# A change to a kernel

A Trainium2 kernel in raw Bass. Each change is traced through the code before it is run; then its result is given, and at the end why.

## The inputs

The reference program's inputs, by name, type and shape:

~~~text
L0_attn_hidden_states: float32 [1, 2048, 128]
L0_attn_Wq: float32 [128, 128]
L0_attn_bq: float32 [128]
L0_attn_Wk: float32 [128, 128]
L0_attn_bk: float32 [128]
L0_attn_Wv: float32 [128, 128]
L0_attn_bv: float32 [128]
L0_ffn_Wg: float32 [8, 128, 128]
L0_ffn_Wu: float32 [8, 128, 128]
L0_ffn_Wd: float32 [8, 128, 128]
L0_ffn_Wr: float32 [128, 8]
L0_ffn_temperature: float32 [1]
L0_c: float32 [1, 128]
L0_wmod: float32 [128, 768]
~~~

## The kernel

This version passes the check below. Parts that the changes do not touch are left out, as marked.

~~~python
from contextlib import ExitStack
import numpy as np
import concourse.bass as bass
from concourse import mybir
F32 = mybir.dt.float32
BF16 = mybir.dt.bfloat16
ACT = mybir.ActivationFunctionType
ALU = mybir.AluOpType
AX_X = mybir.AxisListType.X
P = 128
D = 128
S = 2048
H = 16
HD = D // H
NT = S // P
BANK = 512
NB = S // BANK
TPB = BANK // P
E = 8
EI = 128
EPS = 1e-5
SCALE = 1.0 / float(np.sqrt(np.float32(HD)))
SPLITS = 3
BLOCK = HD * SPLITS
# ... lines 25 to 31 stand in the diff
RING = 3
PSLOTS = 4
MOPS = 4
def previous(k):
    return k - RING if k >= RING else {0: -2, 1: -1, 2: -3}[k]
def adaln_block(nc, x, wq, bq, wk, bk, wv, bv, wg, wu, wd, wr, temp, c, wmod, cos_t, sin_t, ident, tri, out):
    with ExitStack() as ctx:
        def sb(name, shape, dt=F32):
            return ctx.enter_context(nc.sbuf_tensor(name, shape, dt))
        def sem(name):
            return ctx.enter_context(nc.semaphore(name))
        split_dram = nc.dram_tensor("qk_split_scratch", [2, D, SPLITS, S], BF16).ap()
# ... lines 44 to 50 stand in the diff
        ones_row = sb("ones_row", [1, P])
        wmod_sb = sb("wmod_sb", [P, 6 * D])
        cs = sb("cs", [P, 8])
        silu_b = sb("silu_b", [P, P])
        mod = sb("mod", [P, 6])
        gate_raw = sb("gate_raw", [P, 2, D])
        gate_sgn = sb("gate_sgn", [P, 2, D])
        gate_abs = sb("gate_abs", [P, 2, D])
        gate = sb("gate", [P, 2, D])
        wg_sb = sb("wg_sb", [P, E, EI])
        wu_sb = sb("wu_sb", [P, E, EI])
        wd_sb = sb("wd_sb", [P, E, D])
        wr_sb = sb("wr_sb", [P, E])
        temp_sb = sb("temp_sb", [P, 2])
        tri_sb = sb("tri_sb", [P, E, E])
        stats = sb("stats", [P, NT, 6])
        mv = sb("mv", [P, NT, 2])
        var_e = sb("var_e", [P, NT])
        mhalf = sb("mhalf", [P, NT])
        rstd = sb("rstd", [P, NT])
        z_sb = sb("z_sb", [P, NT, D])
        hT = sb("hT", [P, S])
        v_sb = sb("v_sb", [P, NT, D])
        parts = sb("parts", [P, 2, SPLITS, S], BF16)
# ... lines 75 to 80 left out
        m_part = sb("m_part", [P, 2, NT, NB])
# ... lines 82 to 85 left out
        cx = sb("cx", [P, BANK])
        rsum = sb("rsum", [P, TPB, NB])
        ctx_sb = sb("ctx_sb", [P, NT, D])
        cos_sb, sin_sb = probs[:, 0, :], probs[:, 1, :]
        qk_f = probs[:, 2, :]
        qk_t = probs[:, 3, :]
        rt = sb("rt", [P, 14, NT * E])
        cmp = sb("cmp", [P, 2, NT * E * E])
        rs2 = sb("rs2", [P, 8, NT])
        sg = [probs[:, 0, i * BANK:(i + 1) * BANK] for i in range(2)]
# ... lines 96 to 102 stand in the diff
        mod_in = sem("mod_in")
        t_in = sem("t_in")
        f_in = sem("f_in")
# ... lines 106 to 113 stand in the diff
        zT = sem("zT")
        hT_ok = sem("hT_ok")
        w_rot = sem("w_rot")
        col_mm = sem("col_mm")
# ... lines 118 to 124 stand in the diff
        rope = sem("rope")
        part1 = sem("part1")
        rest1 = sem("rest1")
        part2 = sem("part2")
        part3 = sem("part3")
# ... lines 130 to 135 stand in the diff
        m_full = sem("m_full")
        m_done = sem("m_done")
        pv_done = sem("pv_done")
        m_ready = sem("m_ready")
        mT_mm = sem("mT_mm")
        mT_ok = sem("mT_ok")
        cx_ok = sem("cx_ok")
# ... lines 143 to 149 stand in the diff
        zT2 = sem("zT2")
        hT2_ok = sem("hT2_ok")
        log_mm = sem("log_mm")
        sig_in = sem("sig_in")
# ... lines 154 to 160 stand in the diff
        down_mm = sem("down_mm")
        comb_ok = sem("comb_ok")
        y_ok = sem("y_ok")
# ... lines 164 to 168 left out
        def operand_rows(sp, dst_q, dst_k, b, h, done):
            h8 = h * HD
            qs = split_dram[0, bass.ds(h8, HD)] if not isinstance(h, int) else split_dram[0, h8:h8 + HD]
            ks = split_dram[1, bass.ds(h8, HD)] if not isinstance(h, int) else split_dram[1, h8:h8 + HD]
            for i in range(SPLITS):
                rows = slice(i * BLOCK, (i + 1) * BLOCK)
                sp.dma_start(dst_q[rows, b, :],
                             qs[:, i:i + 1, :].broadcast_to([HD, SPLITS, S])).then_inc(done, 16)
                sp.dma_start(dst_k[rows, b, :], ks.rearrange("d j n -> (d j) n")).then_inc(done, 16)
        SET = 2 * SPLITS * 16
        @block.sync
# ... lines 180 to 186 stand in the diff
            sp.dma_start(wu_sb[:], wu.rearrange("e d i -> d e i")).then_inc(f_in, 16)
            sp.dma_start(wd_sb[:], wd.rearrange("e i d -> i e d")).then_inc(f_in, 16)
# ... lines 189 to 200 stand in the diff
            operand_rows(sp, e_q, e_k, 0, 0, sete[0])
            def shift_rows(h, b):
                sp.wait_ge(mT_ok, h + 1)
                sp.dma_start(e_q[SHIFT_ROW:SHIFT_ROW + SPLITS, b, :].rearrange("i (t p) -> i t p", p=P),
                             mT[:]).then_inc(shift[b], 16)
            shift_rows(0, 0)
            def pair(p, first=False, last=False):
                if not last:
                    sp.wait_ge(m_done, (2 * p + 1) * NT * NB)
                    operand_rows(sp, m_q, m_k, 0, 2 * p + 2, setm[0])
                if not first:
                    sp.wait_ge(pv_done, 2 * p * NT)
                operand_rows(sp, e_q, e_k, 1, 2 * p + 1, sete[1])
                shift_rows(2 * p + 1, 1)
                if not last:
                    sp.wait_ge(m_done, (2 * p + 2) * NT * NB)
                    operand_rows(sp, m_q, m_k, 1, 2 * p + 3, setm[1])
                    sp.wait_ge(pv_done, (2 * p + 1) * NT)
                    operand_rows(sp, e_q, e_k, 0, 2 * p + 2, sete[0])
                    shift_rows(2 * p + 2, 0)
            pair(0, first=True)
            with sp.Fori(1, H // 2 - 1) as p:
                pair(p)
            pair(H // 2 - 1, last=True)
            sp.wait_ge(out_ok, NB)
            for i in range(NB):
                t = slice(i * TPB, (i + 1) * TPB)
                sp.dma_start(out[0].rearrange("(t p) d -> p t d", p=P)[:, t, :], o_sb[:, t, :]).then_inc(y_ok, 16)
            sp.wait_ge(y_ok, 16 * NB)
        @block.gpsimd
# ... lines 231 to 239 stand in the diff
                    (m_split[:], 0.0), (v_head[:], 0.0), (v_head[:, :, :, HD:HD + 1], 1.0)]
# ... lines 241 to 247 stand in the diff
                    if not first:
                        pool.wait_ge(pv_done, (h - 1) * NT)
                    src = v_sb[:, :, h * HD:(h + 1) * HD] if isinstance(h, int) else v_sb[:, :, bass.ds(h * HD, HD)]
                    nc.gpsimd.tensor_copy(v_head[:, b, :, 0:HD], src).then_inc(vh_ok, 1)
            pair(0, first=True)
# ... lines 253 to 289 stand in the diff
            act.wait_ge(part3, 2 * NB)
            shift_copy(0)
# ... lines 292 to 298 stand in the diff
                        act.wait_ge(shift[1 - b], 16 * (p + 1))
                        nc.scalar.copy(mT[:], ps[0:SPLITS * NT, AUX, 0:P // 2].bitcast(BF16)).then_inc(mT_ok, 1)
                    if not first or k >= PSLOTS:
                        act.wait_ge(pv_done, step - PSLOTS + 1)
                    for j in range(NB):
                        q = 4 * k + j
                        act.wait_ge(s_full, p * PAIR * NB + q + 1)
                        nc.scalar.activation(probs[:, k % PSLOTS, j * BANK:(j + 1) * BANK],
                                             ps[:, EB + q % RING, :], ACT.Exp, scale=SCALE).then_inc(p_done, 1)
                    if k % NT == 0 and not (first and k == 0):
# ... lines 309 to 312 left out
                        nc.scalar.copy(cx[:], ps[:, ACC, :]).then_inc(cx_ok, 1)
            pair(0, first=True)
            with act.Fori(1, H // 2 - 1) as p:
                pair(p)
            pair(H // 2 - 1, last=True)
# ... lines 318 to 337 stand in the diff
            def link(ins):
                count[0] += 1
# ... lines 340 to 407 stand in the diff
                dve.wait_ge(dch, base + h * MOPS + n + 1)
            def max_step(m, b, k, before=0):
                for j in range(NB):
                    dve.wait_ge(m_full, m * NB + j + 1)
                    nc.vector.tensor_reduce(m_part[:, b, k % NT, j:j + 1], ps[:, MB + (NB * before + j) % RING, :],
                                            AX_X, ALU.max).then_inc(m_done, 1)
            def max_head(h, b, first=False):
                dve.wait_ge(m_done, (h + 1) * NT * NB)
                if not first:
                    dve.wait_ge(mT_mm, h)
                chain(nc.vector.tensor_reduce(m_neg[:], m_part[:, b], AX_X, ALU.max, negate=True), h, 0)
                chain(nc.vector.tensor_copy(m_split[:, 0:NT], m_neg[:]), h, 1)
                chain(nc.vector.tensor_tensor(m_rest[:], m_neg[:], m_split[:, 0:NT], ALU.subtract), h, 2)
                chain(nc.vector.tensor_copy(m_split[:, NT:2 * NT], m_rest[:]), h, 3)
                nc.vector.tensor_tensor(m_split[:, 2 * NT:3 * NT], m_rest[:], m_split[:, NT:2 * NT],
                                        ALU.subtract).then_inc(m_ready, 1)
# ... lines 424 to 431 stand in the diff
                                        ALU.mult).then_inc(ctx_ok, 1)
            dve.wait_ge(pad_ok, 9)
            for m in range(PRO):
                max_step(m, m // NT, m, m)
                if m == NT - 1:
                    max_head(0, 0, first=True)
            def pair(p, first=False, last=False):
                for k in range(PAIR):
                    m = k + PRO
                    if not last or m < PAIR:
                        max_step(p * PAIR + m, (m // NT) % 2, m, k)
                        if m % NT == NT - 1:
                            max_head(2 * p + m // NT, (m // NT) % 2)
                    if k % NT == 2 and not (first and k == 2):
                        normalise(2 * p + k // NT - 1)
            pair(0, first=True)
            with dve.Fori(1, H // 2 - 1) as p:
                pair(p)
            pair(H // 2 - 1, last=True)
# ... lines 451 to 477 stand in the diff
            link(nc.vector.reciprocal(rt[:, 3], rt[:, 2]))
            lower = float(0.5 - np.log(4.0 / 3.0))
            center = float(1.0 / np.e)
            link(nc.vector.tensor_scalar(rt[:, 0], rt[:, 3], -center, None, ALU.add))
            link(nc.vector.tensor_scalar(rt[:, 1], rt[:, 0], -1.0, None, ALU.mult))
            nc.vector.tensor_tensor(rt[:, 4], rt[:, 0], rt[:, 1], ALU.max).then_inc(wexp_in, 1)
            link(nc.vector.tensor_scalar(rt[:, 7], rt[:, 3], lower, None, ALU.is_ge))
            link(nc.vector.tensor_scalar(rt[:, 8], rt[:, 3], 0.5, None, ALU.is_le))
            link(nc.vector.tensor_tensor(rt[:, 7], rt[:, 7], rt[:, 8], ALU.mult))
            dve.wait_ge(wexp, 2)
            link(nc.vector.tensor_tensor(rt[:, 9], rt[:, 5], rt[:, 7], ALU.mult))
            link(nc.vector.tensor_reduce(rs2[:, 0], te(9), AX_X, ALU.add))
            link(nc.vector.tensor_scalar(rs2[:, 1], rs2[:, 0], 1e-8, None, ALU.is_lt))
            link(nc.vector.tensor_scalar(rs2[:, 2], rs2[:, 1], -1.0, 1.0, ALU.mult, ALU.add))
            mine = te(6).unsqueeze(3).broadcast_to([P, NT, E, E])
            other = te(6).unsqueeze(2).broadcast_to([P, NT, E, E])
            cm = [cmp[:, i].rearrange("p (t a b) -> p t a b", a=E, b=E) for i in range(2)]
            link(nc.vector.tensor_tensor(cm[0], other, mine, ALU.is_gt))
            link(nc.vector.tensor_tensor(cm[1], other, mine, ALU.is_equal))
            link(nc.vector.tensor_tensor(cm[1], cm[1], tri_sb[:].unsqueeze(1).broadcast_to([P, NT, E, E]), ALU.mult))
            link(nc.vector.tensor_tensor(cmp[:, 0], cmp[:, 0], cmp[:, 1], ALU.add))
            link(nc.vector.tensor_reduce(rt[:, 10], cmp[:, 0].rearrange("p (t b) -> p t b", b=E), AX_X, ALU.add))
            link(nc.vector.tensor_scalar(rt[:, 11], rt[:, 10], 2.0, None, ALU.is_lt))
            link(nc.vector.tensor_tensor(rt[:, 11], rt[:, 11], rt[:, 6], ALU.mult))
            link(nc.vector.tensor_reduce(rs2[:, 3], te(11), AX_X, ALU.add))
            link(nc.vector.tensor_scalar(rs2[:, 3], rs2[:, 3], 1e-8, None, ALU.max))
            link(nc.vector.reciprocal(rs2[:, 4], rs2[:, 3]))
            link(nc.vector.tensor_tensor(te(11), te(11), wide(rs2[:, 4]), ALU.mult))
            link(nc.vector.tensor_tensor(te(11), te(11), wide(rs2[:, 1]), ALU.mult))
            link(nc.vector.tensor_tensor(te(9), te(9), wide(rs2[:, 2]), ALU.mult))
            link(nc.vector.tensor_tensor(rt[:, 9], rt[:, 9], rt[:, 11], ALU.add))
            link(nc.vector.tensor_reduce(rs2[:, 5], te(9), AX_X, ALU.add))
            link(nc.vector.tensor_scalar(rs2[:, 5], rs2[:, 5], 1e-8, None, ALU.max))
            link(nc.vector.reciprocal(rs2[:, 6], rs2[:, 5]))
            link(nc.vector.tensor_tensor(te(12), te(9), wide(rs2[:, 6]), ALU.mult))
            def combine(n):
                dve.wait_ge(down_mm, n + 1)
                if n >= 1:
                    dve.wait_ge(comb_ok, TPB * n)
                e, tb = n % E, n // E
                for c in range(TPB):
                    t = tb * TPB + c
                    src = ps[:, 4 + n % 2, c * D:(c + 1) * D]
                    wt = te(12)[:, t, e:e + 1]
                    if e == 0:
                        last = nc.vector.tensor_scalar(y_sb[:, t, :], src, wt, None, ALU.mult)
                    else:
                        last = nc.vector.scalar_tensor_tensor(y_sb[:, t, :], src, wt, y_sb[:, t, :], ALU.mult, ALU.add)
                    last.then_inc(comb_ok, 1)
                if e == E - 1:
                    dve.wait_ge(comb_ok, TPB * (n + 1))
                    t = slice(tb * TPB, (tb + 1) * TPB)
# ... lines 530 to 542 stand in the diff
            mm = nc.tensor.matmul
            pe.wait_ge(id_in, 16)
# ... lines 545 to 583 stand in the diff
                mm(ps[:, MB + n % RING, :], m_q[0:SCORE_ROWS, b, k * P:(k + 1) * P],
                   m_k[0:SCORE_ROWS, b, j * BANK:(j + 1) * BANK], start=True, stop=True).then_inc(m_full, 1)
            def shift_transpose(h, read=True):
# ... lines 587 to 589 left out
                nc.tensor.transpose(ps[:, AUX, 0:P // 2].bitcast(BF16), m_split[:], id_b[:]).then_inc(mT_mm, 1)
            def sums_transpose(h):
                pe.wait_ge(cx_ok, h + 1)
                pe.wait_ge(mT_ok, h + 2)
                for c in range(TPB):
                    last = nc.tensor.transpose(ps[:, AUX, c * P:(c + 1) * P], cx[:, c * P:(c + 1) * P], id_f[:])
                last.then_inc(cxT, 1)
# ... lines 597 to 610 stand in the diff
                kt = k % NT
                pe.wait_ge(p_done, (step + 1) * NB)
                for j in range(NB):
                    last = mm(ps[32 * j:32 * j + 32, ACC, :], v_head[:, b, kt, :],
                              probs[:, k % PSLOTS, j * BANK:(j + 1) * BANK], start=(kt == 0), stop=(kt == NT - 1))
                last.then_inc(pv_done, 1)
            def pair(p, first=False, last=False):
                for k in range(PAIR):
                    m = k + PRO
# ... lines 620 to 623 left out
                    do_max = not last or m < PAIR
                    if do_max and m % NT == 0:
                        pe.wait_ge(setm[(m // NT) % 2], SET * (p + m // PAIR + 1))
                    for j in range(NB):
                        q = NB * k + j
                        if not first or q >= RING:
                            pe.wait_ge(p_done, p * PAIR * NB + previous(q) + 1)
                        mm(ps[:, EB + q % RING, :], e_k[:, b, (k % NT) * P:(k % NT + 1) * P],
                           e_q[:, b, j * BANK:(j + 1) * BANK], start=True, stop=True).then_inc(s_full, 1)
                        if do_max:
                            score((m // NT) % 2, m % NT, j, q, (p * PAIR + PRO) * NB + previous(q) + 1)
                    if k == 0:
                        if not first:
                            values(p * PAIR - 1, PAIR - 1)
                    else:
                        if (k - 1) % NT == 0:
                            pe.wait_ge(vh_ok, 2 * p + b + 1)
                            if not first or b == 1:
                                pe.wait_ge(cx_ok, 2 * p + b)
# ... lines 643 to 649 stand in the diff
                pair(p)
            pair(H // 2 - 1, last=True)
            values(H * NT - 1, PAIR - 1)
            pe.wait_ge(cx_ok, H)
            pe.wait_ge(ctx_ok, H - 1)
# ... lines 655 to 669 stand in the diff
                    pe.wait_ge(comb_ok, TPB * (n - 1))
                for cc in range(TPB):
# ... lines 672 to 685 stand in the diff
def tables():
    pos = np.arange(S, dtype=np.float32)
    inv = np.power(10000.0, -2.0 * np.arange(HD // 2) / HD).astype(np.float32)
# ... lines 689 to 691 left out
    before = np.tril(np.ones((E, E), np.float32), -1)
    return {"cos": cos_t, "sin": sin_t, "ident": np.eye(P, dtype=np.float32),
            "tri": np.broadcast_to(before, (P, E, E)).copy()}
def kernel(**inputs):
# ... lines 696 to 702 left out
    args.append(nc.dram_tensor("out_0_dram", (1, S, D), F32, kind="ExternalOutput").ap())
# ... lines 704 to 706 left out
~~~

## The check

Each version is built for the chip and then run in the instruction-level simulator with its race detector on. The run must end, and the outputs must be finite and agree with the reference within bounds. A version can fail by a data race, a semaphore race, a deadlock, NaN or inf, wrong values, a read of memory that it has not written, or a refusal by the build. The simulator fills memory that was never written with NaN and refuses most reads of bytes that still belong to an earlier tile.

## Change 1, to the kernel above

~~~diff
--- before.py
+++ after.py
@@ -25,7 +25,7 @@
 ROWS = BLOCK * SPLITS
 SHIFT_ROW = 96
 SCORE_ROWS = SHIFT_ROW
-LEAD = 4
+LEAD = 3
 PRO = NT + LEAD
 PAIR = 2 * NT
 EB, MB, ACC, AUX = 0, 3, 6, 7
@@ -44,7 +44,8 @@
         ps = ctx.enter_context(nc.psum_tensor("ps", [P, 8, BANK], F32))
         x_sb = sb("x_sb", [P, NT, D])
         w_sb = sb("w_sb", [P, 5, D])
-        b_row = sb("b_row", [1, 5, D])
+        b_row = sb("b_row", [1, 4, D])
+        bv_all = sb("bv_all", [P, D])
         b_col = sb("b_col", [P, 4])
         id_f = sb("id_f", [P, P])
         id_b = sb("id_b", [P, P], BF16)
@@ -96,7 +97,7 @@
         hh = [probs[:, 1, i * BANK:(i + 1) * BANK] for i in range(2)]
         y_sb = probs[:, 2, :].rearrange("p (t d) -> p t d", d=D)
         o_sb = probs[:, 3, :].rearrange("p (t d) -> p t d", d=D)
-        x_in = sem("x_in")
+        x_in = [sem(f"x_in{n}") for n in range(NB)]
         w_in = sem("w_in")
         b_in = sem("b_in")
         c_in = sem("c_in")
@@ -106,8 +107,8 @@
         id_in = sem("id_in")
         ones = sem("ones")
         dch = sem("dch")
-        ach = sem("ach")
-        pch = sem("pch")
+        id_ok = sem("id_ok")
+        rsum_ok = sem("rsum_ok")
         stat_ok = sem("stat_ok")
         rstd_ok = sem("rstd_ok")
         z_ok = sem("z_ok")
@@ -118,7 +119,6 @@
         col_ok = sem("col_ok")
         mod_mm = sem("mod_mm")
         mod_ok = sem("mod_ok")
-        gate_mm = sem("gate_mm")
         silu_ok = sem("silu_ok")
         e1 = sem("e1")
         proj = sem("proj")
@@ -130,6 +130,8 @@
         split_out = sem("split_out")
         vproj = sem("vproj")
         v_ok = sem("v_ok")
+        bv_in = sem("bv_in")
+        vb_ok = sem("vb_ok")
         pad_ok = sem("pad_ok")
         s_full = sem("s_full")
         p_done = sem("p_done")
@@ -143,7 +145,6 @@
         cxT = sem("cxT")
         ctx_ok = sem("ctx_ok")
         vh_ok = sem("vh_ok")
-        x1_ok = sem("x1_ok")
         stat2_ok = sem("stat2_ok")
         rstd2_ok = sem("rstd2_ok")
         z2_ok = sem("z2_ok")
@@ -154,7 +155,6 @@
         sig_e = sem("sig_e")
         wexp_in = sem("wexp_in")
         wexp = sem("wexp")
-        route_ok = sem("route_ok")
         gu_mm = sem("gu_mm")
         silu_done = sem("silu_done")
         h_ok = sem("h_ok")
@@ -180,7 +180,7 @@
         def _(sp):
             for i in range(4):
                 t = slice(i * TPB, (i + 1) * TPB)
-                sp.dma_start(x_sb[:, t, :], x[0].rearrange("(t p) d -> p t d", p=P)[:, t, :]).then_inc(x_in, 16)
+                sp.dma_start(x_sb[:, t, :], x[0].rearrange("(t p) d -> p t d", p=P)[:, t, :]).then_inc(x_in[i], 16)
             sp.dma_start(cos_sb, cos_t).then_inc(t_in, 16)
             sp.dma_start(sin_sb, sin_t).then_inc(t_in, 16)
             sp.dma_start(wg_sb[:], wg.rearrange("e d i -> d e i")).then_inc(f_in, 16)
@@ -189,12 +189,13 @@
             sp.dma_start(wr_sb[:], wr).then_inc(f_in, 16)
             sp.dma_start(temp_sb[:, 0:1], temp.rearrange("(a b) -> a b", a=1).broadcast_to([P, 1])).then_inc(f_in, 16)
             sp.dma_start(tri_sb[:], tri).then_inc(f_in, 16)
-            for qk in range(2):
-                sp.wait_ge(part3, NB * (qk + 1))
-                sp.wait_ge(part2, NB * (qk + 1))
-                sp.wait_ge(part1, NB * (qk + 1))
-                sp.dma_start(split_dram[qk], parts[:, qk]).then_inc(split_out, 16)
-            sp.wait_ge(split_out, 32)
+            for i in range(2 * NB):
+                qk, col = i // NB, slice((i % NB) * BANK, (i % NB + 1) * BANK)
+                sp.wait_ge(part1, i + 1)
+                sp.wait_ge(part2, i + 1)
+                sp.wait_ge(part3, i + 1)
+                sp.dma_start(split_dram[qk, :, :, col], parts[:, qk, :, col]).then_inc(split_out, 16)
+            sp.wait_ge(split_out, 16 * 2 * NB)
             sp.wait_ge(pad_ok, 9)
             operand_rows(sp, m_q, m_k, 0, 0, setm[0])
             operand_rows(sp, m_q, m_k, 1, 1, setm[1])
@@ -231,9 +232,11 @@
         def _(pool):
             nc.gpsimd.memset(mhalf[:], -0.5).then_inc(pad_ok, 1)
             pool.wait_ge(pad_ok, 1)
-            pool.wait_ge(stat_ok, 1)
-            nc.gpsimd.tensor_tensor(rstd[:], var_e[:], mhalf[:], ALU.pow).then_inc(rstd_ok, 1)
-            pool.wait_ge(rstd_ok, 1)
+            for n in range(NB):
+                t = slice(n * TPB, (n + 1) * TPB)
+                pool.wait_ge(stat_ok, n + 1)
+                nc.gpsimd.tensor_tensor(rstd[:, t], var_e[:, t], mhalf[:, t], ALU.pow).then_inc(rstd_ok, 1)
+                pool.wait_ge(rstd_ok, n + 1)
             pads = [(m_q[64:96, :, :].bitcast(F32), 0.0), (m_k[64:96, :, :].bitcast(F32), 0.0),
                     (e_q[64:128, :, :].bitcast(F32), 0.0), (e_k[64:128, :, :].bitcast(F32), 0.0),
                     (e_k[SHIFT_ROW:SHIFT_ROW + SPLITS, :, :], 1.0),
@@ -241,7 +244,18 @@
             for n, (buf, value) in enumerate(pads):
                 nc.gpsimd.memset(buf, value).then_inc(pad_ok, 1)
                 pool.wait_ge(pad_ok, n + 2)
-            pool.wait_ge(v_ok, NB)
+            for i in range(2 * NB):
+                qk, col = i // NB, slice((i % NB) * BANK, (i % NB + 1) * BANK)
+                pool.wait_ge(part2, i + 1)
+                nc.gpsimd.tensor_tensor(parts[:, qk, 2, col], qk_t[:, col], parts[:, qk, 1, col],
+                                        ALU.subtract).then_inc(part3, 1)
+            pool.wait_ge(bv_in, 16)
+            for n in range(NB):
+                t = slice(n * TPB, (n + 1) * TPB)
+                pool.wait_ge(v_ok, n + 1)
+                nc.gpsimd.tensor_tensor(v_sb[:, t, :], v_sb[:, t, :],
+                                        bv_all[:].unsqueeze(1).broadcast_to([P, TPB, D]), ALU.add).then_inc(vb_ok, 1)
+            pool.wait_ge(vb_ok, NB)
             def pair(p, first=False, last=False):
                 for b in range(2):
                     h = 2 * p + b
@@ -253,37 +267,48 @@
             with pool.Fori(1, H // 2 - 1) as p:
                 pair(p)
             pair(H // 2 - 1, last=True)
-            pool.wait_ge(stat2_ok, 1)
-            nc.gpsimd.tensor_tensor(rstd[:], var_e[:], mhalf[:], ALU.pow).then_inc(rstd2_ok, 1)
+            for n in range(NB):
+                t = slice(n * TPB, (n + 1) * TPB)
+                pool.wait_ge(stat2_ok, n + 1)
+                nc.gpsimd.tensor_tensor(rstd[:, t], var_e[:, t], mhalf[:, t], ALU.pow).then_inc(rstd2_ok, 1)
         @block.scalar
         def _(act):
             act.dma_start(cs[:, 0:1], c.rearrange("a d -> d a")).then_inc(c_in, 16)
+            for i, b in ((0, bq), (2, bk)):
+                act.dma_start(b_row[0:1, i, :], b.rearrange("(a d) -> a d", a=1)).then_inc(b_in, 16)
+            for i, w in ((0, wq), (2, wk)):
+                act.dma_start(w_sb[:, i, :], w).then_inc(w_in, 16)
+            act.dma_start(id_f[:], ident).then_inc(id_in, 16)
             act.dma_start(wmod_sb[:], wmod).then_inc(mod_in, 16)
-            act.dma_start(id_f[:], ident).then_inc(id_in, 16)
-            for i, w in ((0, wq), (2, wk), (4, wv)):
-                act.dma_start(w_sb[:, i, :], w).then_inc(w_in, 16)
-            for i, b in ((0, bq), (2, bk), (4, bv)):
-                act.dma_start(b_row[0:1, i, :], b.rearrange("(a d) -> a d", a=1)).then_inc(b_in, 16)
+            act.dma_start(w_sb[:, 4, :], wv).then_inc(w_in, 16)
+            act.dma_start(bv_all[:], bv.rearrange("(a d) -> a d", a=1).broadcast_to([P, D])).then_inc(bv_in, 16)
             act.wait_ge(c_in, 16)
             nc.scalar.activation(cs[:, 1:2], cs[:, 0:1], ACT.Exp, scale=-1.0).then_inc(e1, 1)
             act.wait_ge(id_in, 16)
-            nc.scalar.copy(id_b[:], id_f[:]).then_inc(ach, 1)
+            nc.scalar.copy(id_b[:], id_f[:]).then_inc(id_ok, 1)
             act.wait_ge(mod_ok, 1)
             for n in range(NB):
                 act.wait_ge(zT, n + 1)
                 nc.scalar.activation(hT[:, n * BANK:(n + 1) * BANK], ps[:, n, :], ACT.Identity,
                                      bias=mod[:, 0:1], scale=mod[:, 1:2]).then_inc(hT_ok, 1)
-            for n in range(NB):
+            def values_copy(n):
                 act.wait_ge(vproj, n + 1)
                 nc.scalar.copy(v_sb[:, n * TPB:(n + 1) * TPB, :],
-                               ps[:, 4 + n, :].rearrange("p (t d) -> p t d", d=D)).then_inc(v_ok, 1)
-            for qk in range(2):
-                for n in range(NB):
-                    col = slice(n * BANK, (n + 1) * BANK)
-                    act.wait_ge(rope, qk * NB + n + 1)
-                    nc.scalar.copy(parts[:, qk, 0, col], qk_f[:, col]).then_inc(part1, 1)
-                    act.wait_ge(rest1, qk * NB + n + 1)
-                    nc.scalar.copy(parts[:, qk, 1, col], qk_t[:, col]).then_inc(part2, 1)
+                               ps[:, 4 + n % 2, :].rearrange("p (t d) -> p t d", d=D)).then_inc(v_ok, 1)
+            def second_part(i):
+                qk, col = i // NB, slice((i % NB) * BANK, (i % NB + 1) * BANK)
+                act.wait_ge(rest1, i + 1)
+                nc.scalar.copy(parts[:, qk, 1, col], qk_t[:, col]).then_inc(part2, 1)
+            for i in range(2 * NB):
+                qk, col = i // NB, slice((i % NB) * BANK, (i % NB + 1) * BANK)
+                act.wait_ge(rope, i + 1)
+                nc.scalar.copy(parts[:, qk, 0, col], qk_f[:, col]).then_inc(part1, 1)
+                if i >= 1:
+                    second_part(i - 1)
+                if i % 2 == 0 and i >= 2:
+                    values_copy(i // 2 - 1)
+            second_part(2 * NB - 1)
+            values_copy(NB - 1)
             def shift_copy(h):
                 act.wait_ge(mT_mm, h + 1)
                 nc.scalar.copy(mT[:], ps[0:SPLITS * NT, AUX, 0:P // 2].bitcast(BF16)).then_inc(mT_ok, 1)
@@ -292,7 +317,7 @@
             def pair(p, first=False, last=False):
                 for k in range(PAIR):
                     step = p * PAIR + k
-                    if k in (PAIR // 2 - 2, PAIR - 2) and not (last and k > NT):
+                    if k % NT == NT - 1 and not (last and k > NT):
                         b = 1 if k < NT else 0
                         h = 2 * p + (1 if k < NT else 2)
                         act.wait_ge(mT_mm, h + 1)
@@ -318,20 +343,28 @@
             act.wait_ge(pv_done, H * NT)
             act.wait_ge(cxT, H - 1)
             nc.scalar.copy(cx[:], ps[:, ACC, :]).then_inc(cx_ok, 1)
-            for n in range(NB):
+            def second_norm(n):
                 act.wait_ge(zT2, n + 1)
-                nc.scalar.activation(hT[:, n * BANK:(n + 1) * BANK], ps[:, n, :], ACT.Identity,
+                nc.scalar.activation(hT[:, n * BANK:(n + 1) * BANK], ps[:, ACC + n % 2, :], ACT.Identity,
                                      bias=mod[:, 3:4], scale=mod[:, 4:5]).then_inc(hT2_ok, 1)
+            def silu(n):
+                act.wait_ge(gu_mm, n + 1)
+                if n >= 2:
+                    act.wait_ge(h_ok, n - 1)
+                nc.scalar.activation(sg[n % 2], ps[:, 2 * (n % 2), :], ACT.Silu).then_inc(silu_done, 1)
+            second_norm(0)
+            silu(0)
+            second_norm(1)
+            silu(1)
+            second_norm(2)
+            second_norm(3)
             act.wait_ge(sig_in, 1)
             nc.scalar.activation(rt[:, 1], rt[:, 0], ACT.Exp).then_inc(sig_e, 1)
             act.wait_ge(wexp_in, 1)
             nc.scalar.activation(rt[:, 5], rt[:, 4], ACT.Exp, scale=-1.0 / 0.1).then_inc(wexp, 1)
             nc.scalar.activation(rt[:, 6], rt[:, 4], ACT.Exp, scale=-1.0 / 0.3).then_inc(wexp, 1)
-            for n in range(NB * E):
-                act.wait_ge(gu_mm, n + 1)
-                if n >= 2:
-                    act.wait_ge(h_ok, n - 1)
-                nc.scalar.activation(sg[n % 2], ps[:, 2 * (n % 2), :], ACT.Silu).then_inc(silu_done, 1)
+            for n in range(2, NB * E):
+                silu(n)
         @block.vector
         def _(dve):
             count = [0]
@@ -340,68 +373,76 @@
                 ins.then_inc(dch, 1)
                 dve.wait_ge(dch, count[0])
             nc.vector.memset(ones_row[:], 1.0).then_inc(ones, 1)
+            def statistics(n, done):
+                for t in range(n * TPB, (n + 1) * TPB):
+                    ins = nc.vector.bn_stats(stats[:, t, :], x_sb[:, t, :])
+                link(ins)
+                for t in range(n * TPB, (n + 1) * TPB):
+                    ins = nc.vector.bn_aggr(mv[:, t, :], stats[:, t, :])
+                link(ins)
+                t = slice(n * TPB, (n + 1) * TPB)
+                nc.vector.tensor_scalar(var_e[:, t], mv[:, t, 1], EPS, None, ALU.add).then_inc(done, 1)
+            def standard(n, done):
+                for t in range(n * TPB, (n + 1) * TPB):
+                    nc.vector.tensor_scalar(z_sb[:, t, :], x_sb[:, t, :], mv[:, t, 0:1], rstd[:, t:t + 1],
+                                            ALU.subtract, ALU.mult).then_inc(done, 1)
             for n in range(NB):
-                dve.wait_ge(x_in, 16 * NB)
-                for t in range(n * TPB, (n + 1) * TPB):
-                    last = nc.vector.bn_stats(stats[:, t, :], x_sb[:, t, :])
-            link(last)
-            for t in range(NT):
-                last = nc.vector.bn_aggr(mv[:, t, :], stats[:, t, :])
-            link(last)
-            nc.vector.tensor_scalar(var_e[:], mv[:, :, 1], EPS, None, ALU.add).then_inc(stat_ok, 1)
+                dve.wait_ge(x_in[n], 16)
+                statistics(n, stat_ok)
             dve.wait_ge(e1, 1)
             link(nc.vector.tensor_scalar(cs[:, 2:3], cs[:, 1:2], 1.0, None, ALU.add))
             link(nc.vector.reciprocal(cs[:, 3:4], cs[:, 2:3]))
             link(nc.vector.tensor_tensor(cs[:, 4:5], cs[:, 0:1], cs[:, 3:4], ALU.mult))
             nc.vector.tensor_copy(silu_b[:], cs[:, 4:5].broadcast_to([P, P])).then_inc(silu_ok, 1)
             dve.wait_ge(w_in, 48)
-            dve.wait_ge(b_in, 48)
+            dve.wait_ge(b_in, 32)
             for i in (0, 2):
                 for src, dst in ((w_sb[:, i, :], w_sb[:, i + 1, :]), (b_row[0:1, i, :], b_row[0:1, i + 1, :])):
                     sv = src.rearrange("p (m e) -> p m e", e=2)
                     dv = dst.rearrange("p (m e) -> p m e", e=2)
                     nc.vector.tensor_scalar(dv[:, :, 0], sv[:, :, 1], -1.0, None, ALU.mult).then_inc(w_rot, 1)
                     nc.vector.tensor_copy(dv[:, :, 1], sv[:, :, 0]).then_inc(w_rot, 1)
-            dve.wait_ge(rstd_ok, 1)
-            for t in range(NT):
-                nc.vector.tensor_scalar(z_sb[:, t, :], x_sb[:, t, :], mv[:, t, 0:1], rstd[:, t:t + 1],
-                                        ALU.subtract, ALU.mult).then_inc(z_ok, 1)
-            dve.wait_ge(mod_mm, 1)
-            link(nc.vector.tensor_copy(mod[:], ps[:, 7, 0:6]))
-            nc.vector.tensor_scalar(mod[:].rearrange("p (a b) -> p a b", b=3)[:, :, 1],
-                                    mod[:].rearrange("p (a b) -> p a b", b=3)[:, :, 1], 1.0, None,
-                                    ALU.add).then_inc(mod_ok, 1)
-            dve.wait_ge(gate_mm, 1)
-            link(nc.vector.tensor_copy(gate_raw[:], ps[:, 6, 0:2 * D].rearrange("p (a d) -> p a d", a=2)))
+            for n in range(NB):
+                dve.wait_ge(rstd_ok, n + 1)
+                standard(n, z_ok)
+                if n == 0:
+                    dve.wait_ge(mod_mm, 1)
+                    link(nc.vector.tensor_copy(mod[:], ps[:, 7, 2 * D:2 * D + 6]))
+                    scales = mod[:].rearrange("p (a b) -> p a b", b=3)[:, :, 1]
+                    nc.vector.tensor_scalar(scales, scales, 1.0, None, ALU.add).then_inc(mod_ok, 1)
             dve.wait_ge(col_mm, 1)
-            nc.vector.tensor_copy(b_col[:], ps[:, 5, 0:4]).then_inc(col_ok, 1)
+            nc.vector.tensor_copy(b_col[:], ps[:, 6, 0:4]).then_inc(col_ok, 1)
+            dve.wait_ge(col_ok, 1)
+            def first_rest(i):
+                qk, col = i // NB, slice((i % NB) * BANK, (i % NB + 1) * BANK)
+                dve.wait_ge(part1, i + 1)
+                nc.vector.tensor_tensor(qk_t[:, col], qk_f[:, col], parts[:, qk, 0, col],
+                                        ALU.subtract).then_inc(rest1, 1)
+            dve.wait_ge(t_in, 32)
+            for i in range(2 * NB):
+                qk, n = i // NB, i % NB
+                col = slice(n * BANK, (n + 1) * BANK)
+                bank = 2 * (i % 2)
+                dve.wait_ge(proj, i + 1)
+                if i >= NB:
+                    dve.wait_ge(part2, i - NB + 1)
+                    dve.wait_ge(part3, i - NB + 1)
+                nc.vector.scalar_tensor_tensor(qk_f[:, col], ps[:, bank, :], b_col[:, 2 * qk:2 * qk + 1],
+                                               cos_sb[:, col], ALU.add, ALU.mult).then_inc(dch, 1)
+                count[0] += 1
+                link(nc.vector.scalar_tensor_tensor(qk_t[:, col], ps[:, bank + 1, :], b_col[:, 2 * qk + 1:2 * qk + 2],
+                                                    sin_sb[:, col], ALU.add, ALU.mult))
+                nc.vector.tensor_tensor(qk_f[:, col], qk_f[:, col], qk_t[:, col], ALU.add).then_inc(rope, 1)
+                if i >= 1:
+                    first_rest(i - 1)
+            first_rest(2 * NB - 1)
+            link(nc.vector.tensor_copy(gate_raw[:], ps[:, 7, 0:2 * D].rearrange("p (a d) -> p a d", a=2)))
             link(nc.vector.tensor_scalar(gate_abs[:], gate_raw[:], -1.0, None, ALU.mult))
             link(nc.vector.tensor_tensor(gate_abs[:], gate_abs[:], gate_raw[:], ALU.max))
             link(nc.vector.tensor_scalar(gate_abs[:], gate_abs[:], 0.25, None, ALU.max))
             link(nc.vector.tensor_scalar(gate_sgn[:], gate_raw[:], 0.0, 2.0, ALU.is_ge, ALU.mult))
             link(nc.vector.tensor_scalar(gate_sgn[:], gate_sgn[:], -1.0, None, ALU.add))
             link(nc.vector.tensor_tensor(gate[:], gate_sgn[:], gate_abs[:], ALU.mult))
-            dve.wait_ge(col_ok, 1)
-            dve.wait_ge(t_in, 32)
-            for qk in range(2):
-                for n in range(NB):
-                    i = qk * NB + n
-                    col = slice(n * BANK, (n + 1) * BANK)
-                    dve.wait_ge(proj, i + 1)
-                    bank = 2 * (i % 2)
-                    if i >= NB:
-                        dve.wait_ge(part2, i - NB + 1)
-                    link(nc.vector.scalar_tensor_tensor(qk_f[:, col], ps[:, bank, :], b_col[:, 2 * qk:2 * qk + 1],
-                                                        cos_sb[:, col], ALU.add, ALU.mult))
-                    link(nc.vector.scalar_tensor_tensor(qk_t[:, col], ps[:, bank + 1, :], b_col[:, 2 * qk + 1:2 * qk + 2],
-                                                        sin_sb[:, col], ALU.add, ALU.mult))
-                    nc.vector.tensor_tensor(qk_f[:, col], qk_f[:, col], qk_t[:, col], ALU.add).then_inc(rope, 1)
-                    dve.wait_ge(part1, i + 1)
-                    nc.vector.tensor_tensor(qk_t[:, col], qk_f[:, col], parts[:, qk, 0, col],
-                                            ALU.subtract).then_inc(rest1, 1)
-                    dve.wait_ge(part2, i + 1)
-                    nc.vector.tensor_tensor(parts[:, qk, 2, col], qk_t[:, col], parts[:, qk, 1, col],
-                                            ALU.subtract).then_inc(part3, 1)
             base = count[0]
             def chain(ins, h, n):
                 ins.then_inc(dch, 1)
@@ -424,8 +465,8 @@
             def normalise(h):
                 dve.wait_ge(cxT, h + 1)
                 aux = ps[:, AUX, :].rearrange("p (c j r) -> p c j r", c=TPB, r=32)
-                nc.vector.reciprocal(rsum[:], aux[:, :, :, HD]).then_inc(pch, 1)
-                dve.wait_ge(pch, h + 1)
+                nc.vector.reciprocal(rsum[:], aux[:, :, :, HD]).then_inc(rsum_ok, 1)
+                dve.wait_ge(rsum_ok, h + 1)
                 dst = ctx_sb[:, :, h * HD:(h + 1) * HD] if isinstance(h, int) else ctx_sb[:, :, bass.ds(h * HD, HD)]
                 nc.vector.tensor_tensor(dst.rearrange("p (j c) d -> p c j d", c=TPB), aux[:, :, :, 0:HD],
                                         rsum[:].unsqueeze(3).broadcast_to([P, TPB, NB, HD]),
@@ -451,27 +492,32 @@
             normalise(H - 1)
             count[0] = base + H * MOPS
             dve.wait_ge(ctx_ok, H)
-            link(nc.vector.tensor_tensor(ctx_sb[:], ctx_sb[:], gate[:, 0:1, :].broadcast_to([P, NT, D]), ALU.mult))
-            link(nc.vector.tensor_tensor(x_sb[:], x_sb[:], ctx_sb[:], ALU.add))
-            for t in range(NT):
-                last = nc.vector.bn_stats(stats[:, t, :], x_sb[:, t, :])
-            link(last)
-            for t in range(NT):
-                last = nc.vector.bn_aggr(mv[:, t, :], stats[:, t, :])
-            link(last)
-            nc.vector.tensor_scalar(var_e[:], mv[:, :, 1], EPS, None, ALU.add).then_inc(stat2_ok, 1)
+            for n in range(NB):
+                t = slice(n * TPB, (n + 1) * TPB)
+                link(nc.vector.tensor_tensor(ctx_sb[:, t], ctx_sb[:, t], gate[:, 0:1, :].broadcast_to([P, TPB, D]),
+                                             ALU.mult))
+                link(nc.vector.tensor_tensor(x_sb[:, t], x_sb[:, t], ctx_sb[:, t], ALU.add))
+                statistics(n, stat2_ok)
+                if n >= 1:
+                    dve.wait_ge(rstd2_ok, n)
+                    standard(n - 1, z2_ok)
+            dve.wait_ge(rstd2_ok, NB)
+            standard(NB - 1, z2_ok)
+            def hidden(n):
+                dve.wait_ge(silu_done, n + 1)
+                if n >= 2:
+                    dve.wait_ge(down_mm, n - 1)
+                nc.vector.tensor_tensor(hh[n % 2], sg[n % 2], ps[:, 2 * (n % 2) + 1, :], ALU.mult).then_inc(h_ok, 1)
+            hidden(0)
+            hidden(1)
             dve.wait_ge(f_in, 96)
             link(nc.vector.reciprocal(temp_sb[:, 1:2], temp_sb[:, 0:1]))
-            dve.wait_ge(rstd2_ok, 1)
-            for t in range(NT):
-                nc.vector.tensor_scalar(z_sb[:, t, :], x_sb[:, t, :], mv[:, t, 0:1], rstd[:, t:t + 1],
-                                        ALU.subtract, ALU.mult).then_inc(z2_ok, 1)
             def te(i):
                 return rt[:, i].rearrange("p (t e) -> p t e", e=E)
             def wide(a):
                 return a.unsqueeze(2).broadcast_to([P, NT, E])
             dve.wait_ge(log_mm, 1)
-            nc.vector.tensor_scalar(rt[:, 0], ps[:, 7, 0:NT * E], temp_sb[:, 1:2], -1.0, ALU.mult,
+            nc.vector.tensor_scalar(rt[:, 0], ps[:, ACC, 0:NT * E], temp_sb[:, 1:2], -1.0, ALU.mult,
                                     ALU.mult).then_inc(sig_in, 1)
             dve.wait_ge(sig_e, 1)
             link(nc.vector.tensor_scalar(rt[:, 2], rt[:, 1], 1.0, None, ALU.add))
@@ -530,13 +576,10 @@
                     link(nc.vector.tensor_tensor(y_sb[:, t, :], y_sb[:, t, :],
                                                  gate[:, 1:2, :].broadcast_to([P, TPB, D]), ALU.mult))
                     nc.vector.tensor_tensor(o_sb[:, t, :], x_sb[:, t, :], y_sb[:, t, :], ALU.add).then_inc(out_ok, 1)
-            for n in range(NB * E):
-                dve.wait_ge(silu_done, n + 1)
-                if n >= 2:
-                    dve.wait_ge(down_mm, n - 1)
-                nc.vector.tensor_tensor(hh[n % 2], sg[n % 2], ps[:, 2 * (n % 2) + 1, :], ALU.mult).then_inc(h_ok, 1)
-                if n >= 1:
-                    combine(n - 1)
+            combine(0)
+            for n in range(2, NB * E):
+                hidden(n)
+                combine(n - 1)
             combine(NB * E - 1)
         @block.tensor
         def _(pe):
@@ -545,39 +588,39 @@
             pe.wait_ge(silu_ok, 1)
             pe.wait_ge(mod_in, 16)
             for i in range(6):
-                last = mm(ps[:, 7, i:i + 1], wmod_sb[:, i * D:(i + 1) * D], cs[:, 4:5], start=True, stop=True)
+                mm(ps[:, 7, 2 * D + i:2 * D + i + 1], wmod_sb[:, i * D:(i + 1) * D], cs[:, 4:5], start=True, stop=True)
+            for i, g in enumerate((2, 5)):
+                last = mm(ps[:, 7, i * D:(i + 1) * D], silu_b[:], wmod_sb[:, g * D:(g + 1) * D], start=True, stop=True)
             last.then_inc(mod_mm, 1)
-            for i, g in enumerate((2, 5)):
-                last = mm(ps[:, 6, i * D:(i + 1) * D], silu_b[:], wmod_sb[:, g * D:(g + 1) * D], start=True, stop=True)
-            last.then_inc(gate_mm, 1)
-            pe.wait_ge(w_rot, 8)
-            pe.wait_ge(ones, 1)
-            for i in range(4):
-                last = mm(ps[:, 5, i:i + 1], b_row[0:1, i, :], ones_row[0:1, 0:1], start=True, stop=True)
-            last.then_inc(col_mm, 1)
             for n in range(NB):
                 pe.wait_ge(z_ok, (n + 1) * TPB)
                 for c in range(TPB):
                     last = nc.tensor.transpose(ps[:, n, c * P:(c + 1) * P], z_sb[:, n * TPB + c, :], id_f[:])
                 last.then_inc(zT, 1)
-            pe.wait_ge(col_ok, 1)
-            pe.wait_ge(dch, 6)
-            for n in range(NB):
-                pe.wait_ge(hT_ok, n + 1)
+            pe.wait_ge(w_rot, 8)
+            pe.wait_ge(ones, 1)
+            for i in range(4):
+                last = mm(ps[:, 6, i:i + 1], b_row[0:1, i, :], ones_row[0:1, 0:1], start=True, stop=True)
+            last.then_inc(col_mm, 1)
+            def project_values(n):
+                if n >= 2:
+                    pe.wait_ge(v_ok, n - 1)
                 for c in range(TPB):
                     t = n * TPB + c
-                    dst = ps[:, 4 + n, c * D:(c + 1) * D]
-                    mm(dst, hT[:, t * P:(t + 1) * P], w_sb[:, 4, :], start=True, stop=False)
-                    last = mm(dst, ones_row[:], b_row[0:1, 4, :], start=False, stop=True)
+                    last = mm(ps[:, 4 + n % 2, c * D:(c + 1) * D], hT[:, t * P:(t + 1) * P], w_sb[:, 4, :],
+                              start=True, stop=True)
                 last.then_inc(vproj, 1)
             for i in range(2 * NB):
                 qk, n = i // NB, i % NB
+                pe.wait_ge(hT_ok, min(2 * i + 2, NB))
                 if i >= 2:
                     pe.wait_ge(rope, i - 1)
                 for r in range(2):
                     last = mm(ps[:, 2 * (i % 2) + r, :], w_sb[:, 2 * qk + r, :], hT[:, n * BANK:(n + 1) * BANK],
                               start=True, stop=True)
                 last.then_inc(proj, 1)
+                if i % 2 == 1:
+                    project_values(i // 2)
             def score(b, k, j, n, prev):
                 if prev is not None:
                     pe.wait_ge(m_done, prev)
@@ -597,14 +640,14 @@
             pe.wait_ge(pad_ok, 9)
             pe.wait_ge(v_ok, NB)
             pe.wait_ge(rope, 2 * NB)
-            pe.wait_ge(ach, 1)
+            pe.wait_ge(id_ok, 1)
             for m in range(PRO):
                 if m % NT == 0:
                     pe.wait_ge(setm[m // NT], SET)
                 for j in range(NB):
                     n = NB * m + j
                     score(m // NT, m % NT, j, n, n - RING + 1 if n >= RING else None)
-                if m == NT + 2:
+                if m == NT:
                     shift_transpose(0, read=False)
             def values(step, k):
                 b = (k // NT) % 2
@@ -643,7 +686,7 @@
                         values(p * PAIR + k - 1, k - 1)
                     if k % NT == 2 and not (first and k == 2):
                         sums_transpose(2 * p + b - 1)
-                    if k % NT == NT - 3 and not (last and b == 1):
+                    if k % NT == NT - 2 and not (last and b == 1):
                         shift_transpose(2 * p + b + 1, read=not first or b == 1)
             pair(0, first=True)
             with pe.Fori(1, H // 2 - 1) as p:
@@ -655,15 +698,20 @@
             for cc in range(TPB):
                 lastmm = nc.tensor.transpose(ps[:, AUX, cc * P:(cc + 1) * P], cx[:, cc * P:(cc + 1) * P], id_f[:])
             lastmm.then_inc(cxT, 1)
-            for n in range(NB):
+            def second_transpose(n):
                 pe.wait_ge(z2_ok, (n + 1) * TPB)
+                if n >= 2:
+                    pe.wait_ge(hT2_ok, n - 1)
                 for cc in range(TPB):
-                    lastmm = nc.tensor.transpose(ps[:, n, cc * P:(cc + 1) * P], z_sb[:, n * TPB + cc, :], id_f[:])
+                    lastmm = nc.tensor.transpose(ps[:, ACC + n % 2, cc * P:(cc + 1) * P], z_sb[:, n * TPB + cc, :], id_f[:])
                 lastmm.then_inc(zT2, 1)
-            pe.wait_ge(hT2_ok, NB)
-            for t in range(NT):
-                lastmm = mm(ps[:, 7, t * E:(t + 1) * E], hT[:, t * P:(t + 1) * P], wr_sb[:], start=True, stop=True)
-            lastmm.then_inc(log_mm, 1)
+            def gate_up(n):
+                e, col = n % E, slice((n // E) * BANK, (n // E + 1) * BANK)
+                pe.wait_ge(hT2_ok, n // E + 1)
+                if n >= 2:
+                    pe.wait_ge(h_ok, n - 1)
+                mm(ps[:, 2 * (n % 2), :], wg_sb[:, e, :], hT[:, col], start=True, stop=True)
+                mm(ps[:, 2 * (n % 2) + 1, :], wu_sb[:, e, :], hT[:, col], start=True, stop=True).then_inc(gu_mm, 1)
             def down(n):
                 pe.wait_ge(h_ok, n + 1)
                 if n >= 2:
@@ -672,14 +720,21 @@
                     lastmm = mm(ps[:, 4 + n % 2, cc * D:(cc + 1) * D], hh[n % 2][:, cc * P:(cc + 1) * P],
                                 wd_sb[:, n % E, :], start=True, stop=True)
                 lastmm.then_inc(down_mm, 1)
-            for n in range(NB * E):
-                e, col = n % E, slice((n // E) * BANK, (n // E + 1) * BANK)
-                if n >= 2:
-                    pe.wait_ge(h_ok, n - 1)
-                mm(ps[:, 2 * (n % 2), :], wg_sb[:, e, :], hT[:, col], start=True, stop=True)
-                mm(ps[:, 2 * (n % 2) + 1, :], wu_sb[:, e, :], hT[:, col], start=True, stop=True).then_inc(gu_mm, 1)
-                if n >= 1:
-                    down(n - 1)
+            pe.wait_ge(f_in, 96)
+            second_transpose(0)
+            gate_up(0)
+            second_transpose(1)
+            gate_up(1)
+            second_transpose(2)
+            second_transpose(3)
+            pe.wait_ge(hT2_ok, NB)
+            for t in range(NT):
+                lastmm = mm(ps[:, ACC, t * E:(t + 1) * E], hT[:, t * P:(t + 1) * P], wr_sb[:], start=True, stop=True)
+            lastmm.then_inc(log_mm, 1)
+            down(0)
+            for n in range(2, NB * E):
+                gate_up(n)
+                down(n - 1)
             down(NB * E - 1)
 _INS = ["L0_attn_hidden_states", "L0_attn_Wq", "L0_attn_bq", "L0_attn_Wk", "L0_attn_bk", "L0_attn_Wv", "L0_attn_bv",
         "L0_ffn_Wg", "L0_ffn_Wu", "L0_ffn_Wd", "L0_ffn_Wr", "L0_ffn_temperature", "L0_c", "L0_wmod"]
~~~

### Trace

1. Hunks in order:
- `LEAD` goes from 4 to 3, so `PRO` goes from 20 to 19.
- `b_row` shrinks to 4 rows and `bv_all` is new.
- `x_in` becomes four semaphores. `id_ok`, `rsum_ok`, `bv_in` and `vb_ok` arrive; `ach`, `pch`, `gate_mm`, `x1_ok` and `route_ok` go.
- SP: the split store is cut into 8 column pieces.
- Pool: `rstd` is computed per group, and `part3` and the value bias move here.
- ACT: DMA order, `values_copy` on banks 4 and 5, a staggered `second_part`, `mT` copied at `k % NT == NT - 1`, and `silu` mixed with `second_norm` on banks 6 and 7.
- DVE: `statistics`, `standard`, `first_rest`, the gate computation after rope, logits read from bank 6, and `hidden` split out.
- PE: modulation and gates in bank 7, column biases in bank 6, values interleaved with projection, shift transposes at `m == NT` and `k % NT == NT - 2`, and a new tail order.

2. `LEAD`. The score ring has three banks, 3 to 5. The prologue calls `score(m // NT, m % NT, j, n, n - RING + 1 if n >= RING else None)` with n = 4m + j. For m = 0, n = 0, 1, 2 use banks 3, 4, 5 without a wait, and n = 3 waits `m_done` ≥ 1, which frees bank 3. A middle one, n = 64, uses bank 4 and waits for 62, which covers n = 61 in bank 4. The last trip is m = 18, n = 72 to 75, using banks 3, 4, 5, 3. Here n = 75 waits for 73, so n = 72 has been read.

3. Does the first pair continue the ring correctly? At k = 0, m = 19, `do_max` is true and q = 0. The write is `mm(ps[:, MB + n % RING, :]` with n = q = 0, so bank 3. Its previous owner is n = 75, also in bank 3. The wait passed in is `(p * PAIR + PRO) * NB + previous(q) + 1`, with `previous(0)` = -2: 76 - 2 + 1 = 75. Reduction n = 75 is the 76th increment of `m_done`, so a value of 75 only proves that reductions 0 to 74 have finished.

4. Is that a fault in the table or in the counting? With the old `PRO` of 20 the prologue had 80 scores. Its last three, n = 77, 78, 79, sat in banks 5, 3, 4. The table {0: -2, 1: -1, 2: -3} names exactly 78, 79, 77. With 76 scores the last three, 73, 74, 75, sit in banks 4, 5, 3, so the offsets would have to be -1, -3, -2. `previous` is unchanged. For q = 1 (bank 4) the wait is 76, more than the 74 needed. For q = 2 (bank 5) it is 74, where 75 is needed, but PE has already passed the wait for 76. Only q = 0 is short. Later pairs follow 128 scores of the preceding pair, whose last three are q = 125, 126, 127 in banks 5, 3, 4, so the table fits there.

5. Does another wait cover q = 0? The wait on `setm` needs `m % NT == 0`, and 19 % 16 is 3. The exponent-score wait is skipped for `first` with q = 0. `values` is not called at k = 0 in the first pair. `shift_transpose(0, read=False)` ran at m = 16 and depends on `m_ready` 1, which follows the 64th reduction. The e-operands and shift row depend on `mT_ok` 1, again only as far as reduction 64. Lines 620 to 623 are left out; nothing printed supplies a wait for 76.

6. What does the DVE do meanwhile? `max_step(18, 1, 18, 18)` at j = 3 waits `m_full` ≥ 76 and reads bank 3 + (72 + 3) % 3 = 3. PE may issue q = 0 into bank 3 once reduction 74 has incremented, while reduction 75 is pending or running. A PE write and a DVE read then meet in the same bank and quadrants with no order. The Trainium skill's PSUM page says the hardware neither arbitrates nor stalls such a pair: it raises PSUM_COLLISION, and the reads can return wrong data. This is an ordering hole in one particular access.

7. Shift timing. In a pair, the head's maximum ends at m = 31, k = 12, and PE transposes at k = 14, after the scores that feed it. ACT copies at k = 15 before that step's exponentials, and PE needs the row at k = 16. No cycle appears. In the prologue, `max_head(0, 0, first=True)` needs only the 64 reductions, so the transpose at m = 16 can proceed.

8. Projection. At i = 0, banks 0 and 1 are written after `hT_ok` 2; at i = 1, banks 2 and 3 after 4. At i = 2, `rope` 1 frees bank 0. At i = 7, `rope` 6 covers i = 5's banks 2 and 3. Value group 2 takes bank 4 after `v_ok` 1, and ACT gives that at its i = 2; group 3 waits for 2, given at i = 4. No wait closes a loop.

9. Splits. For i ≥ 4 the DVE waits on `part2` and `part3` at i - 3 before rewriting `qk_t`. Its own `first_rest` already waited on `part1`, so ACT's read of `qk_f` is over. Pool subtracts only SBUF operands, which is legal. ACT's exponentials wait `part3` 8, so overwriting the probs slots is ordered. `b_row` is indexed 0 to 3 only, and `bv_all` is filled under `bv_in` before its read.

10. Bank 7 at the start: bias columns 256 to 261, gate columns 0 to 255, all before `mod_mm`. `gate_raw` reads the gate columns before `max_head(0)`, and PE's first AUX transpose needs `m_ready`, so that closes.

11. Tail. Transposes 2 and 3 wait `hT2_ok` 1 and 2 before reusing banks 6 and 7. Logits wait for 4. `hidden(0)` and `hidden(1)` come before the logits on the DVE; ACT issues both `silu` calls before waiting on `sig_in`, and PE issues both `gate_up` calls before the logits. `down(1)` follows `gate_up(2)`, whose `h_ok` 1 is met. No deadlock there.

12. Weighing: the only fault found is the first pair's q = 0 write to bank 3, guarded by 75 where 76 is needed. It comes before any output. The missing edge is there on every schedule, while a visible wrong value would depend on timing. The forecast is a reported data race between PE's score write and the DVE's last prologue reduction, unless the unseen lines hold a stronger wait.

Verdict before the run: it fails with a data race (chance of passing: 4 in 100).

### Result

The version failed with a data race.

~~~text
PsumBankConflict: PSUM bank conflict (core 0): PE WRITE(ps) and the earlier DVE READ(ps) both use PSUM bank 3, partitions 0-31, and nothing orders them: the earlier instruction is DVE instruction #188 and engine PE is only synchronized with DVE instructions through #187.
Prior Instruction I-2130 : DVE TensorReduce wait:S[m_full]>=76 out=[dt.float32@m_part_set+75:[[128, 128], [1, 1]]] in=[dt.float32@ps_set+1536:[[4096, 128], [1, 512]]] op=AluOpType.max axis=AxisListType.X  update:S[m_done]++1
Current Instruction I-3965 :  PE Matmult wait:S[m_done]>=75 out=[dt.float32@ps_set+1536:[[4096, 128], [1, 512]]] in=[dt.bfloat16@m_k_set+2048:[[4096, 96], [1, 512]], dt.bfloat16@m_q_set+2432:[[4096, 96], [1, 128]]] start_tensor_calc=True stop_tensor_calc=True tile_size=(128, 128) tile_position=(0, 0)  update:S[m_full]++1
~~~

## Trying a fix

Steps 3 and 4 found this fault. The message's `m_done` ≥ 75 is PE's q = 0 score in the first pair, into bank 3. DVE's reduction there, behind `m_full` ≥ 76, is number 75, which only `m_done` ≥ 76 covers.

~~~diff
--- before.py
+++ after.py
@@ -675,5 +675,6 @@
                            e_q[:, b, j * BANK:(j + 1) * BANK], start=True, stop=True).then_inc(s_full, 1)
                         if do_max:
-                            score((m // NT) % 2, m % NT, j, q, (p * PAIR + PRO) * NB + previous(q) + 1)
+                            score((m // NT) % 2, m % NT, j, q,
+                                  (p * PAIR + PRO) * NB + (0 if first and q < RING else previous(q) + 1))
                     if k == 0:
                         if not first:
~~~

The first pair's q = 0, 1 and 2 now wait for `m_done` ≥ 76, so all prologue reductions precede any of these writes. All 76 scores are already issued, so DVE can reach that count without a later PE instruction. Later pairs and exponent scores keep the table, which fits 128 scores. The remaining risk is a second fault in the long change that the early stop hid; the printed handoffs appear closed. Chance of passing: 87 in 100.

The patched version passed the check.

The run confirms that raising the first pair's wait for q = 0 from 75 to 76 closes the reported race, and no further fault appeared; the patched version was not run on a chip. The patch cures the fault and adds no order beyond need: bank 3 requires 76 at q = 0, and q = 1 and 2 come behind that same wait. `LEAD = 3` stays. The other hunks were not tested alone.

## Why change 1 failed

The deciding rule is in the Trainium skill's PSUM page: a TensorE write and a VectorE read of one bank and quadrant must not overlap. On a chip an overlap raises PSUM_COLLISION and can spoil the read; whether it would overlap in time was not run. The two accesses also name the same bytes, so a write that came wholly before the read would replace scores that the reduction still needs; the wait has to put the read first. Before the change, the prologue's 80 scores left bank 3 to n = 78, so `previous(0)` = -2 gave a wait of 79, exactly that reader.

The trace in hindsight. Steps 3 and 4 decided it, and their counts hold. One clause of step 5 is false: the first e-operands do not depend on `mT_ok` 1, since SP issues `operand_rows(sp, e_q, e_k, 0, 0, sete[0])` before `shift_rows(0, 0)` waits for it; only the shift row does. Those operands wait for `split_out` and `pad_ok`, so they still give no wait for the last reduction and the conclusion stands. Step 10 mislabels columns 256 to 261 of bank 7 as bias columns: they hold the modulation values, and the column biases are in bank 6. Step 5 left open that lines 620 to 623 might hold a stronger wait; the result settles that none orders this pair. Its remark that the first shift transpose depends on `m_ready` likely holds but rests on left-out lines, as does the one in step 10. The trace named no second fault, and the patched version, which keeps the projection, split and tail changes, passed the check.

To carry over. When a prologue length changes ahead of a loop that restarts a bank ring at a fixed index, recompute which bank each of the last prologue scores holds, and compare every hard-coded back-offset in the first trip's waits with the reader of that bank.
